# A change to a kernel

A Trainium2 kernel in raw Bass. Each change is traced through the code before it is run; then its result is given, and at the end why.

## The inputs

The reference program's inputs, by name, type and shape:

~~~text
x: float32 [32, 64, 128]
ctx_1024: float32 [32, 64, 128]
L0_xattn_Wq: float32 [128, 128]
L0_xattn_bq: float32 [128]
L0_xattn_Wk: float32 [128, 128]
L0_xattn_bk: float32 [128]
L0_xattn_Wv: float32 [128, 128]
L0_xattn_bv: float32 [128]
L0_xattn_Wo: float32 [128, 128]
L0_xattn_bo: float32 [128]
L0_ffn_w_gate: float32 [128, 8]
L0_ffn_w_g: float32 [8, 128, 176]
L0_ffn_w_u: float32 [8, 128, 176]
L0_ffn_w_d: float32 [8, 176, 128]
L1_xattn_Wq: float32 [128, 128]
L1_xattn_bq: float32 [128]
L1_xattn_Wk: float32 [128, 128]
L1_xattn_bk: float32 [128]
L1_xattn_Wv: float32 [128, 128]
L1_xattn_bv: float32 [128]
L1_xattn_Wo: float32 [128, 128]
L1_xattn_bo: float32 [128]
L1_ffn_gate_w: float32 [128, 8]
L1_ffn_W1: float32 [8, 128, 512]
L1_ffn_b1: float32 [8, 512]
L1_ffn_W2: float32 [8, 512, 128]
L1_ffn_b2: float32 [8, 128]
~~~

## The kernel

This version passes the check below. Parts that the changes do not touch are left out, as marked.

~~~python
import itertools
from contextlib import ExitStack
import numpy as np
import concourse.bass as bass
from concourse import mybir
F32 = mybir.dt.float32
F16 = mybir.dt.float16
BF16 = mybir.dt.bfloat16
U32 = mybir.dt.uint32
ALU = mybir.AluOpType
ACT = mybir.ActivationFunctionType
AX = mybir.AxisListType
P = 128
SEQ = 64
PER_TILE = P // SEQ
D = 128
HEADS = 16
HD = D // HEADS
# ... lines 19 to 23 left out
EXPERTS = 8
M0 = 176
M1 = 512
HID0 = EXPERTS * M0
STEPS0 = HID0 // P
STEPS1 = M1 // P
N0 = 4 * STEPS0
K0 = 2 * STEPS0
LAG0 = 3
G = 4
EPS = 1e-5
WSCALE = 1024.0
ASCALE = 16.0
ROW = D + 4
SLOTS = 2048
ST = 256
EARLY = 12
MT0 = 5
MT1 = 18
MT = MT0 + MT1
LOADS = 4
OUTS = 8
# ... lines 46 to 52 stand in the diff
def build(nc, a, out):
    tokens = a["x"].shape[0] * a["x"].shape[1]
    TILES = tokens // P
    GROUPS = TILES // G
    GT = G * P
    with ExitStack() as ctx:
        def sb(name, shape, dt):
            return ctx.enter_context(nc.sbuf_tensor(name, shape, dt))
        def sems(names, suffix=""):
            return {n: ctx.enter_context(nc.semaphore(n + suffix)) for n in names.split()}
        x = sb("x_res", [P, TILES, D], F32)
        mv = sb("mean_var", [P, TILES, 2], F32)
        rstd = sb("rstd", [P, TILES], F32)
        mv_now = sb("mv_now", [P, 2 * G, 2], F32)
        act_warm = sb("act_warm", [P, 2], F32)
        zero_eps = sb("zero_eps", [P, 2], F32)
        b1_now = sb("b1_now", [P, STEPS1, MT], F32)
        minus_half = sb("minus_half", [P, 1], F32)
# ... lines 71 to 75 left out
        expert_rows = sb("expert_rows", [P, HID0], F16)
# ... lines 77 to 94 left out
        b2_rows = sb("b2_rows", [P, EXPERTS, D], F16)
# ... lines 96 to 113 left out
        w0_flat = sb("w0", [P, 3 * 2 * HID0], F16)
        wg, wu, wd = (w0_flat[:, 2 * HID0 * n:2 * HID0 * (n + 1)].rearrange("p (i f) -> p i f", i=2) for n in range(3))
# ... lines 116 to 124 left out
        b2_raw = q_T[0:33, :, :].rearrange("p i n -> p (i n)").bitcast(F32)[:, 0:EXPERTS * D].rearrange("p (e d) -> p e d", e=EXPERTS)
        b2_hi = q_T[0:33, 1, 0:EXPERTS * D].rearrange("p (e d) -> p e d", e=EXPERTS)
        sums = keys[:, :, :, :].rearrange("p i j k -> p (i j k)").bitcast(F32)[:, 0:2 * TILES * D].rearrange("p (c t d) -> p c t d", c=2, d=D)
        filler = filler_rows[:, :].bitcast(U32).unsqueeze(1).broadcast_to([P, 2, 4 * ROW])
        passed = expert_rows[:, 0:2 * MT * EXPERTS].bitcast(F32).rearrange("p (t e) -> p t e", e=EXPERTS)
        weighed = expert_rows[:, 2 * MT * EXPERTS:4 * MT * EXPERTS].bitcast(F32).rearrange("p (t e) -> p t e", e=EXPERTS)
        w_stage0 = [w12_flat[:, :].bitcast(F32)[:, n * HID0:(n + 1) * HID0] for n in range(3)]
        area = sb("area", [P, 13136], F32)
        used = [0]
        def carve(shape, dt):
            n = int(np.prod(shape)) * (4 if dt == F32 else 2) // 4
# ... lines 136 to 162 left out
        combT = carve([tokens], F16)
# ... lines 164 to 174 left out
        comb = carve([TILES, EXPERTS], F32)
        comb_words = used[0]
        comb16 = carve([TILES, P], F16)
# ... lines 178 to 200 left out
        ys = [part[:, n, :, :] for part in (area[:, 6144:7168].rearrange("p (n h d) -> p n h d", n=4, h=2),
                                            fx[:, 2:4, :].rearrange("p g (m h d) -> p (g m) h d", m=2, h=2)) for n in range(4)]
        ps = ctx.enter_context(nc.psum_tensor("ps", [P, 8, 512], F32))
# ... lines 204 to 208 left out
        s = sems("ld_x0 ld_x1 ld_x2 ld_x3 ld_c0 ld_c1 ld_c2 ld_c3 ld_w0 ld_w1 ld_k ld_s col_ps cols ids ones wt_ps wt_hi wt_lo ct_ps ct_hi ct_lo "
                 "small_hi small_lo zero st agg ag rs out_d ch0_in ch_in0 ch_in1 ch_hi ch_lo init bv bo_ps bo b2")
        KV = sems("k_ps k_hi k_lo v_ps v_hi v_lo kd0 kd1 xh xt_ps xt q_ps q_hi q_lo", "_kv")
        A = sems("s_half s_ps mx mh ml mt_ps mt fold ex p_ps p_hi p_f p_lo p_lop o_ps rd on ot_ps ot y_ps res", "_a")
        F = [sems("xh xt_ps xt_hi lg_ps lg top idx ex pr up act hi lo down "
                  + ("gu xd xt_lo oh cb c16 ct_ps ct_a ct_d res t1 gt", "sa a16 rk_ps rk bs place tbl b1_ps b1 slots_ps xs_hi xs_lo gate y "
                     "tok nm wq sc ld0 ld1 ld2 ld3 so0 so1 so2 so3 so4 so5 so6 so7 sum0 sum1 sum2 sum3 add")[l], f"_f{l}") for l in range(2)]
# ... lines 216 to 241 left out
        def value_parts(j, h2):
            rows = slice(64 * h2, 64 * h2 + 64)
            f = ps[rows, 4 + j % 2, :].rearrange("p (s a h v) -> p s a h v", s=4, h=2, v=HD)[:, :, :, h2, :]
            hi, lo = (vals[rows, c, 2 * j:2 * j + 2, :, :, h2, 0:HD].rearrange("p t b a v -> p (t b) a v") for c in range(2))
            return hi, lo, f
        block = ctx.enter_context(nc.Block())
        @block.sync
        def _(sp):
# ... lines 250 to 259 left out
            def place_keys(l, part):
                n0, n1 = ((0, 1), (1, GROUPS))[part]
                r = slice(GT * n0, GT * n1)
# ... lines 263 to 265 left out
                for n in range(QUADS):
                    for j in range(QUAD):
                        rows = slice(32 * n + HD * j, 32 * n + HD * j + HD)
                        sp.dma_start(keys[rows, :, j, r], k_T[rows, :, r]).then_inc((KV["kd0"], KV["kd1"])[part], 16)
# ... lines 270 to 283 left out
            for dst, name in ((iota8, "iota8"), (expert_rows, "expert_rows"), (table, "table"), (before16, "before16"), (filler_rows, "filler")):
# ... lines 285 to 292 left out
            for n in range(FILLS):
                r = slice(EXPERTS * SLOTS // FILLS * n, EXPERTS * SLOTS // FILLS * (n + 1))
# ... lines 295 to 298 left out
            for r in (0, 32):
                sp.dma_start(b2_raw[r:r + 1, :, :], a["L1_ffn_b2"].rearrange("(o e) d -> o e d", o=1)).then_inc(s["b2"], 16)
# ... lines 301 to 306 left out
            sp.dma_start(b1_rows, a["L1_ffn_b1"]).then_inc(s["b2"], 16)
            q = F[1]
            sp.wait_ge(q["tbl"], 2)
            rows = [sp.value_load(row_i[0:1, j:j + 1], min_val=0, max_val=EXPERTS * SLOTS) for j in range(LOADS)]
            sp.wait_ge(q["sa"], 2 * 16 * EARLY)
            for j in range(MT):
# ... lines 313 to 315 left out
                if j >= LOADS:
                    sp.wait_ge(q["slots_ps"], j - LOADS + 1)
                    sp.wait_ge(q["gate"], j - LOADS + 1)
                    rows.append(sp.value_load(row_i[0:1, j:j + 1], min_val=0, max_val=EXPERTS * SLOTS))
                row = rows[j]
# ... lines 321 to 333 left out
        def _(act):
# ... lines 335 to 337 left out
            def weights_high(l):
                act.wait_ge(s["wt_ps"], l + 1)
                nc.scalar.activation(wq32[:, l, :], ps[:, 6, 0:P], ACT.Copy, scale=ASCALE).then_inc(s["wt_hi"], 1)
                nc.scalar.activation(wo32[:, l, :], ps[:, 6, 3 * P:4 * P], ACT.Copy, scale=ASCALE).then_inc(s["wt_hi"], 1)
                nc.scalar.activation(wT[:, 0, 4 * l + 1:4 * l + 4, :], ps[:, 6, P:4 * P].rearrange("p (a b) -> p a b", a=3),
                                     ACT.Copy, scale=ASCALE).then_inc(s["wt_hi"], 1)
# ... lines 344 to 348 left out
            def values_high(l, j):
                act.wait_ge(KV["v_ps"], 2 * GROUPS * l + j + 1)
                for h2 in range(2):
                    hi, lo, f = value_parts(j, h2)
                    nc.scalar.activation(hi, f, ACT.Copy).then_inc(KV["v_hi"], 1)
            def turned_queries(l, g):
# ... lines 355 to 357 left out
                nc.scalar.activation(xT32[:, g % 2, :], ps[:, 6, :], ACT.Copy).then_inc(KV["xt"], 1)
# ... lines 359 to 363 left out
            def split_high(n):
                c, r = n // 4, slice(n % 4 * HID0 // 4, (n % 4 + 1) * HID0 // 4)
                act.wait_ge(s["ch0_in"], 16 * 3)
                nc.scalar.activation(w_out[c][:, 0, r], w_stage0[c][:, r], ACT.Copy, scale=WSCALE).then_inc(s["ch_hi"], 1)
            def attention(l):
                q = A
                def step(t):
# ... lines 371 to 374 left out
                    if alive(t + 1):
                        act.wait_ge(q["p_ps"], 2 * T + 3)
                        positive_wait(act, q["o_ps"], T)
                        nc.scalar.activation(pT[:, (t + 1) % 2, 0, 0:4, :], ps[:, 4, :].rearrange("p (a b) -> p a b", a=4),
                                             ACT.Copy).then_inc(q["p_hi"], 1)
                    if alive(t + 2):
                        act.wait_ge(q["mt_ps"], T + 3)
                        positive_wait(act, q["fold"], 2 * T + 2)
                        nc.scalar.activation(m_T[:, t % 2, :], m_bank, ACT.Copy).then_inc(q["mt"], 1)
                    if alive(t + 1):
                        act.wait_ge(q["p_ps"], 2 * T + 4)
                        nc.scalar.activation(pT[:, (t + 1) % 2, 0, 4:8, :], ps[:, 5, :].rearrange("p (a b) -> p a b", a=4),
                                             ACT.Copy).then_inc(q["p_hi"], 1)
                    if alive(t - 1):
                        act.wait_ge(q["ot_ps"], T)
                        positive_wait(act, q["y_ps"], T - 2)
                        nc.scalar.activation(oT[:, (t - 1) % 2, :], ps[:, 7, 0:P], ACT.Copy).then_inc(q["ot"], 1)
                    if l == 1 and alive(t - 3):
                        turned_rows(t - 3)
                    if alive(t + 2):
                        for h in range(2):
                            act.wait_ge(q["fold"], 2 * T + 5 + h)
                            positive_wait(act, q["p_ps"], 2 * T + 1 + h)
                            nc.scalar.activation(probs[:, t % 2, h * HALF:(h + 1) * HALF], ps[:, 2 * (t % 2) + h, :], ACT.Exp,
                                                 scale=float(HD) ** -0.5 / ASCALE ** 2).then_inc(q["ex"], 1)
                    if alive(t + 1):
                        positive_wait(act, q["p_lop"], T)
                        nc.scalar.activation(p_f[:, (t + 1) % 2, :], ps[:, 5, :], ACT.Copy).then_inc(q["p_f"], 1)
# ... lines 403 to 413 left out
            def rows_normalise(j):
                act.wait_ge(F[1]["nm"], j + 1)
                nc.scalar.activation(rows32[:, j, 0:D], x[:, j, :], ACT.Identity, bias=shift[:, j:j + 1], scale=rstd[:, j:j + 1]).then_inc(F[1]["xh"], 1)
            def turned_rows(j):
                q = F[1]
                act.wait_ge(q["xt_ps"], j + 1)
                positive_wait(act, q["lg_ps"], j - 1)
                nc.scalar.activation(xT_now[:, j % 2, :], ps[:, 6, 3 * P:4 * P], ACT.Copy).then_inc(q["xt_hi"], 1)
            def routing_high(q, p):
                t0, t1 = PARTS[p]
                act.wait_ge(q["xt_ps"], p + 1)
                nc.scalar.activation(xTa[:, 0, t0 * P:t1 * P], ps[:, part_bank[p], 0:(t1 - t0) * P], ACT.Copy).then_inc(q["xt_hi"], 1)
            def sort_rows():
                q = F[1]
                for t in range(TILES + 1, TILES + 4):
                    if alive(t - 2):
                        rows_normalise(t - 2)
                    if alive(t - 3):
                        turned_rows(t - 3)
# ... lines 433 to 447 stand in the diff
                nc.scalar.activation(prob[:, :, 1], diff, ACT.Exp).then_inc(q["ex"], 1)
                nc.scalar.activation(act_warm[:, l:l + 1], minus_half[:, :], ACT.Silu)
            def experts0():
                q = F[0]
                for n in range(N0 + 1):
                    if n < N0:
                        act.wait_ge(q["gu"], n + 1)
                        positive_wait(act, q["gt"], n - 3)
                        nc.scalar.activation(act_f[:, n % 4, :], ps[:, n % 2, :], ACT.Silu, scale=1 / WSCALE).then_inc(q["act"], 1)
                    if n >= 1:
# ... lines 458 to 463 stand in the diff
                    if n % K0 in CHUNK_STEPS:
                        c = 4 * (n // K0) + CHUNK_STEPS.index(n % K0)
                        act.wait_ge((s["ch_in0"], s["ch_in1"])[c % 2], 16 * (c // 2 + 1))
                        nc.scalar.activation(w12[:, 0, c, :], w_stage[:, c % 2, :], ACT.Copy, scale=WSCALE).then_inc(s["ch_hi"], 1)
            def experts1():
                q = F[1]
                def slots_high(j):
                    act.wait_ge(q["slots_ps"], j + 1)
                    positive_wait(act, q["up"], 2 * j - 2)
                    nc.scalar.activation(xs_T[:, j % 2, 0, :], ps[:, 4 + j % 2, 0:ST], ACT.Copy).then_inc(q["xs_hi"], 1)
                def weigh(j):
                    act.wait_ge(q["down"], j + 1)
                    positive_wait(act, SO[j % OUTS], 32 * (j // OUTS))
                    nc.scalar.activation(ys[j % OUTS], ps[:, 6 + j % 2, 0:ST].rearrange("p (h d) -> p h d", h=2), ACT.Copy,
                                         scale=1 / WSCALE).then_inc(q["y"], 1)
                def first_biases(part):
                    t0, t1 = ((0, MT0), (MT0, MT))[part]
                    act.wait_ge(q["b1_ps"], part + 1)
                    if part == 1:
                        act.wait_ge(q["down"], 3)
                    nc.scalar.activation(b1_now[:, :, t0:t1], ps[:, (3, 6)[part], ST:ST + STEPS1 * (t1 - t0)].rearrange("p (f j) -> p f j", f=STEPS1),
                                         ACT.Copy).then_inc(q["b1"], 1)
# ... lines 486 to 489 left out
                for j in range(MT):
                    if j == MT0:
                        act.wait_ge(q["b1"], 2)
                    for u in range(2):
                        n = 2 * j + u
                        act.wait_ge(q["up"], n + 1)
                        positive_wait(act, q["lo"], n - 3)
                        for f in range(2):
                            nc.scalar.activation(act_f[:, n % 4, f * ST:(f + 1) * ST], ps[:, n % 4, f * ST:(f + 1) * ST], ACT.Gelu,
                                                 bias=b1_now[:, 2 * u + f, j:j + 1], scale=1 / WSCALE).then_inc(q["act"], 1)
# ... lines 500 to 513 left out
                for g in range(GROUPS):
                    act.wait_ge(SUM[g], 32)
                    for t in range(G * g, G * g + G):
                        nc.scalar.activation(sums[:, 1, t, :], sums[:, 1, t, :], ACT.Copy, scale=prob[:, t, 1:2]).then_inc(q["wq"], 1)
            weights_high(0)
            act.wait_ge(s["col_ps"], 1)
            nc.scalar.activation(cols[:, :], ps[:, 5, 0:P], ACT.Copy)
            nc.scalar.activation(bias16[:, :], ps[:, 5, N_B1:N_B1 + 6], ACT.Copy, scale=ASCALE).then_inc(s["cols"], 1)
            act.wait_ge(s["cols"], 1)
            act.wait_ge(s["zero"], 3)
            def context_high(g):
                act.wait_ge(s["ct_ps"], g + 1)
                nc.scalar.activation(ctx_T[:, 0, g * GT:(g + 1) * GT], ps[:, g % 2, :], ACT.Copy).then_inc(s["ct_hi"], 1)
# ... lines 527 to 557 left out
        def _(pool):
# ... lines 559 to 562 left out
            nc.gpsimd.memset(comb16.rearrange("p t c -> p (t c)").bitcast(F32), 0.0).then_inc(s["zero"], 1)
            nc.gpsimd.memset(every16[:, :], 1.0).then_inc(s["zero"], 1)
            nc.gpsimd.memset(b2_rows[:, :, :].rearrange("p e d -> p (e d)").bitcast(F32), 0.0).then_inc(s["zero"], 1)
            def rstds(t, width, n, slot=0):
                pool.wait_ge(s["agg"], n + width)
                nc.gpsimd.tensor_tensor(mv[:, bass.ds(t, width), :], mv_now[:, slot:slot + width, :],
                                        zero_eps[:, :].unsqueeze(1).broadcast_to([P, width, 2]), ALU.add).then_inc(s["ag"], width)
                pool.wait_ge(s["ag"], n + width)
                nc.gpsimd.tensor_tensor(rstd[:, bass.ds(t, width)], mv[:, bass.ds(t, width), 1:2].rearrange("p a o -> p (a o)"),
                                        minus_half[:, 0:1].broadcast_to([P, width]), ALU.pow).then_inc(s["rs"], width)
            def row_normalise(l, t):
                pool.wait_ge(s["rs"], 2 * l * TILES + G * (t // G + 1))
                nc.gpsimd.tensor_scalar(fx[:, row_slot(l, t // G), (t % G) * P:(t % G + 1) * P], x[:, t, :], mv[:, t, 0:1], rstd[:, t:t + 1],
                                        ALU.subtract, ALU.mult).then_inc(KV["xh"], 1)
# ... lines 577 to 580 left out
            def attention(l):
                q = A
                def step(t):
                    T = TILES * l + t
                    if l == 1 and alive(t - 2):
                        j = t - 2
                        pool.wait_ge(s["ag"], j + 3 * TILES + 1)
                        nc.gpsimd.tensor_tensor(rstd[:, j:j + 1], mv[:, j, 1:2], minus_half[:, 0:1], ALU.pow).then_inc(s["rs"], 1)
                    if l == 0 and alive(t - 2):
                        j = t - 2
                        rstds(j, 1, j + TILES, j % 2)
                        if j < POOL_ROWS:
                            pool.wait_ge(s["rs"], j + (2 * l + 1) * TILES + 1)
                            nc.gpsimd.tensor_scalar(rows_now[j // G][:, j % G * P:(j % G + 1) * P], x[:, j, :], mv[:, j, 0:1], rstd[:, j:j + 1],
                                                    ALU.subtract, ALU.mult).then_inc(F[l]["xh"], 1)
                    if alive(t + 3):
# ... lines 597 to 603 left out
                        nc.gpsimd.tensor_tensor(m_lo, m4, m_hi, ALU.subtract).then_inc(q["ml"], 1)
                    if alive(t + 1):
                        pool.wait_ge(q["p_f"], T + 2)
                        pool.wait_ge(q["p_hi"], 2 * T + 4)
                        positive_wait(pool, q["o_ps"], T)
                        nc.gpsimd.tensor_tensor(pT[:, (t + 1) % 2, 1, 4:8, :].rearrange("p a b -> p (a b)"), p_f[:, (t + 1) % 2, :],
                                                pT[:, (t + 1) % 2, 0, 4:8, :].rearrange("p a b -> p (a b)"), ALU.subtract).then_inc(q["p_lop"], 1)
                    if l == 1 and TILES // 2 <= t <= TILES:
                        scatter(t - TILES // 2)
                pool.wait_ge(KV["q_ps"], GROUPS * (l + 1))
                for t in range(-3, TILES + 2):
                    step(t)
            def scatter(t):
                q = F[1]
                if t == 0:
                    pool.wait_ge(q["tok"], 1)
                pool.wait_ge(q["place"], next(p for p, (t0, t1) in enumerate(SORT_PARTS) if t0 <= t < t1) + 1)
                pool.wait_ge(q["xh"], t + 1)
# ... lines 622 to 644 stand in the diff
                if g >= 1 and 1 <= k <= G:
                    row_normalise(1, G * (g - 1) + k - 1)
            rstds(TILES - G, G, 3 * TILES - G)
            for t in range(TILES - G, TILES):
                row_normalise(1, t)
            pool.wait_ge(s["init"], 16 * (5 + FILLS + 1))
            nc.gpsimd.tensor_copy(rows32[:, :, D + 2], token_id).then_inc(F[1]["tok"], 1)
            attention(1)
            q = F[1]
            for t in range(TILES // 2 + 1, TILES):
                scatter(t)
            for j in range(MT):
                pool.wait_ge(q["gate"], j + 1)
                pool.wait_ge(q["y"], j + 1)
                for h in range(2):
                    nc.gpsimd.indirect_dma_start(out=expert_sums, out_offset=bass.IndirectOffsetOnAxis(ap=to_row[:, j, h:h + 1], axis=0),
                                                 in_=ys[j % OUTS][:, h, :], in_offset=None).then_inc(SO[j % OUTS], 16)
        @block.vector
        def _(dve):
# ... lines 664 to 676 left out
            def weights_low(l):
                dve.wait_ge(s["wt_hi"], 3 * l + 3)
                nc.vector.scalar_tensor_tensor(wT[:, 1, 4 * l + 1:4 * l + 4, :].rearrange("p a b -> p (a b)"), ps[:, 6, P:4 * P], ASCALE,
                                               wT[:, 0, 4 * l + 1:4 * l + 4, :].rearrange("p a b -> p (a b)"),
                                               ALU.mult, ALU.subtract).then_inc(s["wt_lo"], 1)
            def value_bias_columns():
                for l in range(2):
                    nc.vector.tensor_copy(bv_cols[:, l, 0, 0:64:32], bias16[:, 3 * l + 2:3 * l + 3].broadcast_to([P, 2])).then_inc(s["bv"], 1)
                dve.wait_ge(s["bv"], 2)
                for l in range(2):
                    nc.vector.tensor_tensor(bv_cols[:, l, 1, 0:64:32], bias16[:, 3 * l + 2:3 * l + 3].broadcast_to([P, 2]), bv_cols[:, l, 0, 0:64:32],
                                            ALU.subtract).then_inc(s["bv"], 1)
            def output_bias():
# ... lines 690 to 697 left out
                nc.vector.tensor_tensor(bias_rows[32:33, :, :], bias_sum[32:33, :, :], bias_hi[32:33, :, :], ALU.subtract).then_inc(s["bo"], 1)
# ... lines 699 to 708 left out
            def constant_parts():
                dve.wait_ge(s["zero"], 2)
                for h2 in range(2):
                    r = slice(64 * h2, 64 * h2 + 64)
# ... lines 713 to 715 left out
            def small_operands():
                nc.vector.tensor_scalar(gate_w[:, 0, 0, :], gate_raw[:, 0, :], WSCALE, None, ALU.mult).then_inc(s["small_hi"], 1)
                dve.wait_ge(s["small_hi"], 1)
                nc.vector.scalar_tensor_tensor(gate_w[:, 0, 1, :], gate_raw[:, 0, :], WSCALE, gate_w[:, 0, 0, :],
                                               ALU.mult, ALU.subtract).then_inc(s["small_lo"], 1)
            def keys_low(l, g):
                dve.wait_ge(KV["k_hi"], GROUPS * l + g + 1)
                r = slice(g * GT, (g + 1) * GT)
                nc.vector.scalar_tensor_tensor(k_T[:, 1, r], ps[:, 2 + g % 2, :], bias16[:, 3 * l + 1:3 * l + 2], k_T[:, 0, r],
                                               ALU.add, ALU.subtract).then_inc(KV["k_lo"], 1)
            def values_low(l, j):
                for h2 in range(2):
                    dve.wait_ge(KV["v_hi"], 4 * GROUPS * l + 2 * j + h2 + 1)
                    hi, lo, f = value_parts(j, h2)
                    nc.vector.tensor_tensor(lo, f, hi, ALU.subtract).then_inc(KV["v_lo"], 1)
            def queries_low(l, g):
                dve.wait_ge(KV["q_hi"], GROUPS * l + g + 1)
                r = slice(g * GT, (g + 1) * GT)
                nc.vector.scalar_tensor_tensor(q_T[:, 1, r], ps[:, 7, :], bias16[:, 3 * l:3 * l + 1], q_T[:, 0, r],
                                               ALU.add, ALU.subtract).then_inc(KV["q_lo"], 1)
            def attention(l):
# ... lines 737 to 751 left out
                def row_shift(t):
                    dve.wait_ge(s["rs"], t + 3 * TILES + 1)
                    nc.vector.scalar_tensor_tensor(shift[:, t:t + 1], mv_now[:, t % 2, 0:1], -1.0, rstd[:, t:t + 1],
                                                   ALU.mult, ALU.mult).then_inc(F[1]["nm"], 1)
                def step(t):
# ... lines 757 to 765 left out
                    if alive(t - 1):
# ... lines 767 to 771 left out
                        for b in range(PER_TILE):
                            rows = slice(64 * b, 64 * b + 64)
                            nc.vector.tensor_tensor(
                                o_n[rows, u, :].rearrange("p (a h v) -> p a h v", h=2, v=HD), o[rows, :, b, :, 0:HD],
                                rden[rows, u, :].rearrange("p (a h o) -> p a h o", h=2, o=1).broadcast_to([64, PAIRS, 2, HD]),
# ... lines 777 to 781 left out
                    if alive(t + 1):
                        dve.wait_ge(q["p_hi"], 2 * T + 3)
                        positive_wait(dve, q["o_ps"], T)
                        nc.vector.tensor_tensor(pT[:, (t + 1) % 2, 1, 0:4, :].rearrange("p a b -> p (a b)"), ps[:, 4, :],
                                                pT[:, (t + 1) % 2, 0, 0:4, :].rearrange("p a b -> p (a b)"), ALU.subtract).then_inc(q["p_lo"], 1)
# ... lines 787 to 833 left out
            def choose(i):
                q = F[1]
                t0, t1 = SORT_PARTS[i]
                r, n = slice(t0, t1), t1 - t0
# ... lines 838 to 849 left out
                nc.vector.tensor_tensor(pick[:, r, :, :], iota8[:, :].unsqueeze(1).unsqueeze(1).broadcast_to([P, n, 2, EXPERTS]),
                                        rows32[:, r, D:D + 2].unsqueeze(3).broadcast_to([P, n, 2, EXPERTS]), ALU.is_equal).then_inc(q["rk"], 1)
                dve.wait_ge(q["rk"], next(rank_steps))
                nc.vector.tensor_tensor(chosen16[:, r, :], pick[:, r, 0, :], pick[:, r, 1, :], ALU.add).then_inc(q["a16"], 1)
            def locate(i):
                q = F[1]
                t0, t1 = SORT_PARTS[i]
                r, n = slice(t0, t1), t1 - t0
                dve.wait_ge(q["rk_ps"], i + 1)
                base = first_row if i == 0 else bases[:, i % 2, :]
                nc.vector.tensor_tensor(ranked[:, 0:n, :], ps[:, 7, 352:352 + n * EXPERTS].rearrange("p (t e) -> p t e", e=EXPERTS),
                                        base.unsqueeze(1).broadcast_to([P, n, EXPERTS]), ALU.add).then_inc(q["rk"], 1)
                nc.vector.tensor_tensor(bases[:, (i + 1) % 2, :], ps[:, 7, 384:392], base, ALU.add).then_inc(q["bs"], 1)
                dve.wait_ge(q["rk"], next(rank_steps))
                nc.vector.tensor_tensor(picked[:, 0:n, :, :], pick[:, r, :, :], ranked[:, 0:n, :].unsqueeze(2).broadcast_to([P, n, 2, EXPERTS]),
# ... lines 865 to 870 left out
            def sort_rows():
# ... lines 872 to 875 left out
                nc.vector.tensor_tensor(diff, top_v[:, :, 1], top_v[:, :, 0], ALU.subtract).then_inc(q["pr"], 1)
# ... lines 877 to 884 left out
            over_e = lambda ap, n: ap.unsqueeze(1).broadcast_to([P, n, EXPERTS])
            over_t = lambda ap, n: ap.unsqueeze(2).broadcast_to([P, n, EXPERTS])
            def whole_tiles():
                q = F[1]
                nc.vector.tensor_tensor(spans, counts.unsqueeze(2).broadcast_to([P, EXPERTS, 8]),
                                        multiples.unsqueeze(1).broadcast_to([P, EXPERTS, 8]), ALU.is_gt).then_inc(q["rk"], 1)
# ... lines 891 to 893 left out
            def last_tiles(number):
                q = F[1]
                nc.vector.tensor_tensor(spans, upto, number.unsqueeze(1).broadcast_to([P, EXPERTS, EXPERTS]), ALU.mult).then_inc(q["rk"], 1)
# ... lines 897 to 919 left out
            def early_counts():
                q = F[1]
                nc.vector.scalar_tensor_tensor(counts, bases[:, 0, :], 1.0 - ST, first_row, ALU.add, ALU.subtract).then_inc(q["rk"], 1)
# ... lines 923 to 926 left out
            def early_tiles():
                q = F[1]
                last_tiles(tiles_of)
                nc.vector.tensor_tensor(begin, ends, tiles_of, ALU.subtract).then_inc(q["rk"], 1)
                dve.wait_ge(q["rk"], next(rank_steps))
                tile_experts(0, MT0)
            def early_rows():
# ... lines 934 to 937 left out
                nc.vector.scalar_tensor_tensor(done[:, 0:EXPERTS], ends, float(MT0), begin, ALU.min, ALU.subtract).then_inc(q["rk"], 1)
                dve.wait_ge(q["rk"], next(rank_steps))
                nc.vector.tensor_tensor(done_step, done[:, 1:EXPERTS + 1], done[:, 0:EXPERTS], ALU.subtract).then_inc(q["rk"], 1)
# ... lines 941 to 943 left out
            def late_table():
                q = F[1]
                nc.vector.tensor_tensor(counts, bases[:, len(SORT_PARTS) % 2, :], first_row, ALU.subtract).then_inc(q["rk"], 1)
                dve.wait_ge(q["rk"], next(rank_steps))
                whole_tiles()
                nc.vector.tensor_tensor(left, tiles_of, done[:, 0:EXPERTS], ALU.subtract).then_inc(q["rk"], 1)
                dve.wait_ge(q["rk"], next(rank_steps))
                nc.vector.tensor_tensor(begin, left, done_step, ALU.subtract).then_inc(q["rk"], 1)
# ... lines 952 to 955 left out
            def chunk0_low(n):
                c, r = n // 4, slice(n % 4 * HID0 // 4, (n % 4 + 1) * HID0 // 4)
                dve.wait_ge(s["ch_hi"], n + 1)
                nc.vector.scalar_tensor_tensor(w_out[c][:, 1, r], w_stage0[c][:, r], WSCALE, w_out[c][:, 0, r],
                                               ALU.mult, ALU.subtract).then_inc(s["ch_lo"], 1)
            def routing(l):
# ... lines 962 to 968 left out
                nc.vector.tensor_tensor(diff, top_v[:, :, 1], top_v[:, :, 0], ALU.subtract).then_inc(q["pr"], 1)
                dve.wait_ge(q["idx"], TILES)
                nc.vector.tensor_copy(top_f, top_i[:, :, 0:2]).then_inc(q["idx"], 1)
                dve.wait_ge(q["idx"], TILES + 1)
                dve.wait_ge(s["init"], 80)
                for c in range(2):
                    nc.vector.tensor_tensor(one_hot[:, c, :, :], iota8[:, :].unsqueeze(1).broadcast_to([P, TILES, EXPERTS]),
                                            top_f[:, :, c:c + 1].broadcast_to([P, TILES, EXPERTS]), ALU.is_equal).then_inc(q["oh"], 1)
                dve.wait_ge(q["ex"], 1)
                nc.vector.tensor_scalar(diff, prob[:, :, 1], 1.0, None, ALU.add).then_inc(q["pr"], 1)
                dve.wait_ge(q["pr"], 2)
                nc.vector.reciprocal(prob[:, :, 0], diff).then_inc(q["pr"], 1)
                dve.wait_ge(q["pr"], 3)
                nc.vector.tensor_tensor(prob[:, :, 1], prob[:, :, 1], prob[:, :, 0], ALU.mult).then_inc(q["pr"], 1)
                dve.wait_ge(q["pr"], 4)
                dve.wait_ge(q["oh"], 2)
                for c in range(2):
                    nc.vector.tensor_tensor(one_hot[:, c, :, :], one_hot[:, c, :, :],
                                            prob[:, :, c:c + 1].broadcast_to([P, TILES, EXPERTS]), ALU.mult).then_inc(q["oh"], 1)
# ... lines 988 to 996 stand in the diff
                nc.vector.tensor_copy(combT[:, 0:tokens // 2], half_bank[6]).then_inc(q["ct_d"], 1)
            def activated(n):
                q = F[0]
                dve.wait_ge(q["act"], n + 1)
                nc.vector.scalar_tensor_tensor(act_f[:, n % 4, :], ps[:, 2 + n % 2, :], 1 / WSCALE, act_f[:, n % 4, :],
                                               ALU.mult, ALU.mult).then_inc(q["t1"], 1)
            def normalise(l, t):
                dve.wait_ge(s["rs"], t + (1 + (2 * l + 1) * TILES))
                nc.vector.tensor_scalar(rows_now[t // G][:, t % G * P:(t % G + 1) * P], x[:, t, :], mv[:, t, 0:1], rstd[:, t:t + 1],
                                        ALU.subtract, ALU.mult).then_inc(F[l]["xd"], 1)
            def rank(q, p):
                t0, t1 = PARTS[p]
                dve.wait_ge(q["lg_ps"], p + 1)
                nc.vector.tensor_scalar(logits[:, t0:t1, :], ps[:, part_bank[p], 0:(t1 - t0) * EXPERTS].rearrange("p (t e) -> p t e", e=EXPERTS),
                                        1 / WSCALE, None, ALU.mult).then_inc(q["lg"], 1)
                dve.wait_ge(q["lg"], p + 1)
                for t in range(t0, t1):
# ... lines 1014 to 1017 left out
            def low(q, p):
                t0, t1 = PARTS[p]
                dve.wait_ge(q["xt_hi"], p + 1)
                nc.vector.tensor_tensor(xTa[:, 1, t0 * P:t1 * P], ps[:, part_bank[p], 0:(t1 - t0) * P], xTa[:, 0, t0 * P:t1 * P],
                                        ALU.subtract).then_inc(q["xt_lo"], 1)
            def experts0():
                q = F[0]
                nc.vector.memset(wait_carrier[:, :], 0.0).then_inc(q["res"], 1)
                for n in range(N0):
# ... lines 1027 to 1029 left out
                    positive_wait(dve, q["lo"], n - 3)
                    dve.wait_ge(q["up"], n + 1)
                    nc.vector.tensor_tensor(gated[:, n % 4, :], ps[:, 4 + n % 2, :], act_f[:, n % 4, :], ALU.mult).then_inc(q["gt"], 1)
                    for h in range(2):
                        if (n - h) % K0 in CHUNK_STEPS:
                            c = 4 * ((n - h) // K0) + CHUNK_STEPS.index((n - h) % K0)
                            dve.wait_ge(s["ch_hi"], PIECES + c + 1)
                            r = slice(h * M1, (h + 1) * M1)
                            nc.vector.scalar_tensor_tensor(w12[:, 1, c, r], w_stage[:, c % 2, r], WSCALE, w12[:, 0, c, r],
                                                           ALU.mult, ALU.subtract).then_inc(s["ch_lo"], 1)
                    if n > STEPS0 and (n - 4) % STEPS0 == 0:
                        residual0(n // STEPS0 - 1)
            def residual0(g):
                q = F[0]
                dve.wait_ge(q["down"], STEPS0 * (g + 1))
                nc.vector.scalar_tensor_tensor(
                    x[:, G * g:G * g + G, :].rearrange("p t d -> p (t d)"), ps[:, 6 + g % 2, :], 1 / WSCALE,
# ... lines 1047 to 1056 left out
            def experts1():
                q = F[1]
                def arrive(j):
                    m = j % LOADS
                    dve.wait_ge(q["xs_hi"], j + 1)
                    nc.vector.tensor_tensor(xs_T[:, j % 2, 1, :], ps[:, 4 + j % 2, 0:ST], xs_T[:, j % 2, 0, :], ALU.subtract).then_inc(q["xs_lo"], 1)
# ... lines 1063 to 1071 left out
                for j in range(MT):
                    for u in range(2):
# ... lines 1074 to 1078 left out
                        nc.vector.tensor_tensor(hid1[:, n % 8, 1, :], act_f[:, n % 4, :], hid1[:, n % 8, 0, :], ALU.subtract).then_inc(q["lo"], 1)
# ... lines 1080 to 1095 left out
            def context_low(g):
                dve.wait_ge(s["ct_hi"], g + 1)
                r = slice(g * GT, (g + 1) * GT)
                nc.vector.tensor_tensor(ctx_T[:, 1, r], ps[:, g % 2, :], ctx_T[:, 0, r], ALU.subtract).then_inc(s["ct_lo"], 1)
# ... lines 1100 to 1136 left out
        def _(pe):
# ... lines 1138 to 1156 left out
            def project_keys(l, g):
# ... lines 1158 to 1160 left out
                if l == 1 and g < 2:
                    pe.wait_ge(F[0]["gt"], N0 - 1 + g)
                r = slice(g * GT, (g + 1) * GT)
# ... lines 1164 to 1194 left out
            def attention(l):
# ... lines 1196 to 1199 left out
                def step(t):
# ... lines 1201 to 1235 left out
                    if alive(t + 2):
                        v = t % 2
                        pe.wait_ge(q["mt"], T + 3)
                        for h in range(2):
                            r = slice(64 * h, 64 * h + 64)
# ... lines 1241 to 1279 left out
                def scores(t, v, odd):
                    for first, i in ((0, 0), (0, 1), (2, 0), (0, 2), (2, 1), (2, 2)):
                        n = first + odd
                        rows = slice(32 * n, 32 * n + 32)
                        qi, ki = ((0, 0), (0, 1), (1, 0))[i]
                        for b in range(PER_TILE):
                            tok = slice(P * t + SEQ * b, P * t + SEQ * b + SEQ)
                            mm = pe.matmul(ps[64 * b:64 * b + 64, 2 * v + n // 2, HALF // 2 * odd:HALF // 2 * (odd + 1)].rearrange("p (j k) -> p j k", j=QUAD),
                                           q_T[rows, qi, tok], keys[rows, ki, :, tok], start=(odd == 0 and i == 0), stop=False, skip_group_check=True)
# ... lines 1289 to 1343 left out
            def part_logits(l, p):
# ... lines 1345 to 1348 left out
                for t in range(t0, t1):
                    r = slice(t * P, (t + 1) * P)
# ... lines 1351 to 1353 left out
            def routing(l):
# ... lines 1355 to 1363 left out
                pe.wait_ge(q["c16"], 2)
                for t in range(TILES):
                    c = (t % 8) * P
                    mm = pe.transpose(half_bank[6 + t // 8][:, c:c + P], comb16[:, t, :], ident16[:, :])
                    if t % 8 == 7:
                        mm.then_inc(q["ct_ps"], 1)
            def down(dst, h, w, first, last):
                for t in range(G):
                    r = slice(t * P, (t + 1) * P)
                    mm = three(dst[:, r], (h[:, 0, r], h[:, 1, r]), w, start=first and t == 0, stop=last, skip_group_check=True)
                return mm
            def place0(n):
                i, k = divmod(n, K0)
                f = slice((k % STEPS0) * P, (k % STEPS0 + 1) * P)
                tok = slice(1024 * i + GT * (k // STEPS0), 1024 * i + GT * (k // STEPS0) + GT)
                return i, k, f, tok
            def gate_up(n):
                i, k, f, tok = place0(n)
                xs = (xTa[:, 0, tok], xTa[:, 1, tok])
# ... lines 1383 to 1400 stand in the diff
                        j = n - LAG0
                        pe.wait_ge(q["lo"], j + 1)
                        g, f = divmod(j, STEPS0)
                        if f == 0 and g >= 2:
# ... lines 1405 to 1410 stand in the diff
                    pe.wait_ge(LD[j % LOADS], 16 * (j // LOADS + 1))
                    positive_wait(pe, q["xs_lo"], j - 1)
                    for h in range(2):
                        mm = pe.transpose(ps[:, 4 + j % 2, h * P:(h + 1) * P], slots32[:, j % LOADS, h, 0:D], ident[:, :])
                    mm.then_inc(q["slots_ps"], 1)
                def first_biases(part):
                    t0, t1 = ((0, MT0), (MT0, MT))[part]
                    pe.wait_ge(q["tbl"], 3 * part + 3)
                    for f in range(STEPS1):
                        c = ST + f * (t1 - t0)
                        mm = pe.matmul(ps[:, (3, 6)[part], c:c + t1 - t0], b1_rows[:, f * P:(f + 1) * P], own_e[0:EXPERTS, t0:t1], start=True, stop=True)
                    mm.then_inc(q["b1_ps"], 1)
                def up(j, e):
                    pe.wait_ge(q["xs_lo"], j + 1)
                    for u in range(2):
                        n = 2 * j + u
                        positive_wait(pe, q["act"], 2 * (n - 3))
                        for f2 in range(2):
                            f = 2 * u + f2
                            fs = slice(f * P, (f + 1) * P)
                            mm = three(ps[:, n % 4, f2 * ST:(f2 + 1) * ST], (w1[:, 0, e, fs], w1[:, 1, e, fs]),
                                       (xs_T[:, j % 2, 0, :], xs_T[:, j % 2, 1, :]))
                        mm.then_inc(q["up"], 1)
                def down(j, e):
                    positive_wait(pe, q["y"], j - 1)
                    if j == 2:
                        first_biases(1)
                    dst = [ps[:, 6 + j % 2, h * P:(h + 1) * P] for h in range(2)]
                    for h in range(2):
                        pe.matmul(dst[h], two_rows[:, :], b2_rows[:, e, :], start=(h == 0), stop=False, skip_group_check=True)
                    for f in range(STEPS1):
                        n = 2 * j + f // 2
                        if f % 2 == 0:
                            pe.wait_ge(q["lo"], n + 1)
                        w = (w2[:, 0, e, f, :], w2[:, 1, e, f, :])
                        for h in range(2):
                            r = slice((2 * (f % 2) + h) * P, (2 * (f % 2) + h + 1) * P)
                            mm = three(dst[h], (hid1[:, n % 8, 0, r], hid1[:, n % 8, 1, r]), w,
                                       start=False, stop=(f == STEPS1 - 1), skip_group_check=True)
# ... lines 1450 to 1456 stand in the diff
                turn(1)
                pe.wait_ge(q["b1"], 1)
                for j in range(MT + 2):
                    if j < MT:
                        if j + 1 == MT0:
                            pe.wait_ge(q["tbl"], 4)
                        if j + 1 < MT:
                            experts.append(pe.value_load(expert_i[0:1, j + 1:j + 2], min_val=0, max_val=EXPERTS - 1))
                        up(j, experts[j])
                        if j + 2 < MT:
                            turn(j + 2)
                    if j >= 2:
                        down(j - 2, experts[j - 2])
            transpose_weights(0)
            pe.wait_ge(s["ld_k"], 16 * 6)
            pe.transpose(ps[:, 5, 0:P], col_raw[:, :], ident[:, :]).then_inc(s["col_ps"], 1)
            transpose_context(0)
            transpose_context(1)
# ... lines 1475 to 1483 left out
            attention(0)
            routing(0)
            experts0()
            project_keys(1, 2)
            project_keys(1, 3)
            pe.wait_ge(F[0]["res"], GROUPS)
            turn_queries(1, 0)
            for g in range(GROUPS):
                project_values(1, VALUES_AT[g][0])
                if g == 0:
                    pe.wait_ge(F[0]["res"], GROUPS + 1)
                project_queries(1, g)
                for j in VALUES_AT[g][1:]:
                    project_values(1, j)
                if g + 1 < GROUPS:
                    turn_queries(1, g + 1)
            attention(1)
            sort_rows()
# ... lines 1502 to 1509 stand in the diff
    lane = np.arange(P)[:, None]
    table[:, 0:16] = SLOTS + 16 * lane + np.arange(16)
    table[:, 16:24] = ST * np.arange(8)
    table[:, 24] = lane[:, 0]
    table[:, 25:25 + MT] = np.arange(MT)
    table[:, 48:48 + 2 * MT] = 2 * SLOTS + P * np.arange(2 * MT) + lane
    table[:, 96:160] = (np.arange(8)[None, :] <= np.arange(8)[:, None]).reshape(-1)
    table[:, 160:168] = SLOTS * np.arange(8)
    table[:, 168:168 + MT] = ST * np.arange(MT)
    fill = np.zeros((P, 4, ROW), np.float32)
    fill[:, :, D:D + 2] = 255
    fill[:, :, D + 2] = 2 ** 20
    earlier = (lane < np.arange(P)[None, :]).astype(np.float16)
    p, c = np.arange(P)[:, None], np.arange(HALF)[None, :]
    minus = -((p % 32 < 2 * QUAD) & (p // 32 % 2 == c // (HALF // 2)) & (p % QUAD == c // SEQ % QUAD)).astype(np.float16)
    return {"minus_ones": minus, "table": table, "filler": fill.reshape(P, 4 * ROW), "before16": earlier, "ident": np.eye(P, dtype=np.float32), "expert_rows": rows, "two_rows": two,
            "iota8": np.broadcast_to(np.arange(EXPERTS, dtype=np.float32), (P, EXPERTS)).copy()}
def kernel(**inputs):
# ... lines 1528 to 1531 left out
    for name, value in {**inputs, **constants()}.items():
        v = np.ascontiguousarray(value)
# ... lines 1534 to 1539 left out
~~~

## The check

Each version is built for the chip and then run in the instruction-level simulator with its race detector on. The run must end, and the outputs must be finite and agree with the reference within bounds. A version can fail by a data race, a semaphore race, a deadlock, NaN or inf, wrong values, a read of memory that it has not written, or a refusal by the build. The simulator fills memory that was never written with NaN and refuses most reads of bytes that still belong to an earlier tile. The race detector takes semaphore waits and drains, with what follows from them, as order. Queue order serves between TensorE's matmuls and transposes, except in the row-tile case below; on another engine it does not order a compute instruction's write after an earlier compute instruction's read, whatever the distance. It also counts as data races, when nothing orders them, two engines on one PSUM bank and 32-partition quadrant, reads included; two matmuls from different row tiles of one tiling mode into one bank and quadrant; and two Pool instructions in which different Q7 cores both read or both write the same 16 partitions, the cores being counted from each operand's start partition. A wait on an engine's compute instruction covers its earlier compute instructions. Most reads of SBUF or PSUM bytes last written under another tensor's name are refused, padding included.

## Change 1, to the kernel above

~~~diff
--- before.py
+++ after.py
@@ -46,7 +46,8 @@
 FILLS = 16
 SORT_PARTS = ((0, 4), (4, 8), (8, 10), (10, EARLY), (EARLY, 14), (14, 15), (15, 16))
 TABLE = 192
-HI_ROW, LO_ROW = 0, 32
+HI_ROW, LO_ROW = 0, 8
+GATE_ROWS = 32
 def positive_wait(eng, sem, value):
     if not isinstance(value, int) or value > 0:
         eng.wait_ge(sem, value)
@@ -433,15 +434,17 @@
                 act.wait_ge(q["pr"], 1)
                 nc.scalar.activation(prob[:, :, 1], diff, ACT.Exp).then_inc(q["ex"], 1)
                 nc.scalar.activation(act_warm[:, 1:2], minus_half[:, :], ACT.Gelu)
-            def output_bias_rows():
-                act.wait_ge(s["b2"], 32)
-                nc.scalar.activation(b2_rows[0:1, :, :], b2_raw[0:1, :, :], ACT.Copy, scale=WSCALE)
-                nc.scalar.activation(b2_hi[32:33, :, :], b2_raw[32:33, :, :], ACT.Copy, scale=WSCALE).then_inc(s["b2"], 1)
-                act.wait_ge(s["b2"], 33)
-                nc.scalar.activation(b2_raw[32:33, :, :], b2_raw[32:33, :, :], ACT.Copy, scale=WSCALE).then_inc(s["b2"], 1)
+            def output_bias_rows(part):
+                if part == 0:
+                    act.wait_ge(s["b2"], 32)
+                    nc.scalar.activation(b2_rows[0:1, :, :], b2_raw[0:1, :, :], ACT.Copy, scale=WSCALE)
+                if part == 1:
+                    nc.scalar.activation(b2_hi[32:33, :, :], b2_raw[32:33, :, :], ACT.Copy, scale=WSCALE).then_inc(s["b2"], 1)
+                if part == 2:
+                    act.wait_ge(s["b2"], 33)
+                    nc.scalar.activation(b2_raw[32:33, :, :], b2_raw[32:33, :, :], ACT.Copy, scale=WSCALE).then_inc(s["b2"], 1)
             def routing(l):
                 q = F[l]
-                output_bias_rows()
                 routing_high(q, 3)
                 routing_high(q, 4)
                 act.wait_ge(q["pr"], 1)
@@ -458,6 +461,8 @@
                         act.wait_ge(q["gt"], n)
                         positive_wait(act, q["down"], n - 4)
                         nc.scalar.activation(hid[:, (n - 1) % 4, 0, :], gated[:, (n - 1) % 4, :], ACT.Copy).then_inc(q["hi"], 1)
+                    if n in (5, 6, 7):
+                        output_bias_rows(n - 5)
                     if n == 3:
                         act.wait_ge(q["ct_ps"], 2)
                         nc.scalar.activation(combT[:, tokens // 2:tokens], half_bank[7], ACT.Copy).then_inc(q["ct_a"], 1)
@@ -622,23 +627,23 @@
                 for c in range(2):
                     nc.gpsimd.indirect_dma_start(out=sorted_rows, out_offset=bass.IndirectOffsetOnAxis(ap=place[:, t, c:c + 1], axis=0),
                                                  in_=rows32[:, t, :].bitcast(U32), in_offset=None).then_inc(q["sa"] if t < EARLY else q["sc"], 16)
-            def output_bias_rows():
-                pool.wait_ge(s["rs"], 2 * TILES)
+            def output_bias_rows(half):
+                r = slice(half * EXPERTS // 2, (half + 1) * EXPERTS // 2)
                 pool.wait_ge(s["b2"], 34)
-                nc.gpsimd.tensor_tensor(b2_rows[32:33, :, :], b2_raw[32:33, :, :], b2_hi[32:33, :, :], ALU.subtract).then_inc(s["b2"], 1)
-                pool.wait_ge(s["b2"], 35)
+                nc.gpsimd.tensor_tensor(b2_rows[32:33, r, :], b2_raw[32:33, r, :], b2_hi[32:33, r, :], ALU.subtract).then_inc(s["b2"], 1)
             pool.wait_ge(s["zero"], 4)
             pool.wait_ge(s["ones"], 2)
             for g in range(GROUPS):
                 rstds(G * g, G, G * g, g % 2 * G)
                 queries_normalise(g)
             attention(0)
-            output_bias_rows()
             q = F[0]
             for n in range(N0):
                 pool.wait_ge(q["hi"], n + 1)
                 nc.gpsimd.tensor_tensor(hid[:, n % 4, 1, :], gated[:, n % 4, :], hid[:, n % 4, 0, :],
                                         ALU.subtract).then_inc(q["lo"], 1)
+                if n in (8, 9):
+                    output_bias_rows(n - 8)
                 g, k = divmod(n - 6, STEPS0)
                 if g >= 1 and k == 0:
                     rstds(G * (g - 1), G, G * (g - 1) + 2 * TILES)
@@ -988,9 +993,11 @@
                 dve.wait_ge(q["oh"], 4)
                 nc.vector.tensor_tensor(comb, one_hot[:, 0, :, :], one_hot[:, 1, :, :], ALU.add).then_inc(q["cb"], 1)
                 dve.wait_ge(q["cb"], 1)
-                nc.vector.tensor_copy(comb16[:, :, HI_ROW:HI_ROW + EXPERTS], comb).then_inc(q["c16"], 1)
+                twice = comb.unsqueeze(2).broadcast_to([P, TILES, 2, EXPERTS])
+                rows = comb16[:, :, 0:2 * GATE_ROWS].rearrange("p t (b c) -> p t b c", b=2)
+                nc.vector.tensor_copy(rows[:, :, :, HI_ROW:HI_ROW + EXPERTS], twice).then_inc(q["c16"], 1)
                 dve.wait_ge(q["c16"], 1)
-                nc.vector.tensor_tensor(comb16[:, :, LO_ROW:LO_ROW + EXPERTS], comb, comb16[:, :, HI_ROW:HI_ROW + EXPERTS],
+                nc.vector.tensor_tensor(rows[:, :, :, LO_ROW:LO_ROW + EXPERTS], twice, rows[:, :, :, HI_ROW:HI_ROW + EXPERTS],
                                         ALU.subtract).then_inc(q["c16"], 1)
                 activated(0)
                 dve.wait_ge(q["ct_ps"], 1)
@@ -1383,18 +1390,23 @@
                 positive_wait(pe, F[0]["gt"], n - 1)
                 three(ps[:, k % 2, :], (wg[:, 0, f], wg[:, 1, f]), xs)
                 three(ps[:, 2 + k % 2, :], (wu[:, 0, f], wu[:, 1, f]), xs).then_inc(F[0]["gu"], 1)
+            def spread_gates(n):
+                q = F[0]
+                if n == K0:
+                    pe.wait_ge(q["ct_a"], 1)
+                positive_wait(pe, q["gt"], n)
+                for b in range(2):
+                    _, k, f, tok = place0(n + b)
+                    rows = slice(GATE_ROWS * b, GATE_ROWS * b + GATE_ROWS)
+                    pe.matmul(ps[:, 4 + k % 2, :], expert_rows[rows, f], combT[rows, tok], start=True, stop=True).then_inc(q["up"], 1)
             def experts0():
                 q = F[0]
                 pe.wait_ge(q["ct_d"], 1)
+                spread_gates(0)
                 for n in range(N0 + LAG0):
                     if n < N0:
-                        _, k, f, tok = place0(n)
                         if n >= 2:
                             gate_up(n)
-                        if n == K0:
-                            pe.wait_ge(q["ct_a"], 1)
-                        positive_wait(pe, q["gt"], n - 1)
-                        pe.matmul(ps[:, 4 + k % 2, :], expert_rows[:, f], combT[:, tok], start=True, stop=True).then_inc(q["up"], 1)
                     elif n > N0:
                         project_keys(1, n - N0 - 1)
                     if n >= LAG0:
@@ -1405,6 +1417,8 @@
                             pe.wait_ge(q["res"], g)
                         down(ps[:, 6 + g % 2, :], hid[:, j % 4, :, :],
                              (wd[:, 0, f * P:(f + 1) * P], wd[:, 1, f * P:(f + 1) * P]), f == 0, f == STEPS0 - 1).then_inc(q["down"], 1)
+                    if n % 2 == 0 and 2 <= n < N0:
+                        spread_gates(n)
             def experts1():
                 q = F[1]
                 def turn(j):
@@ -1450,7 +1464,7 @@
                     mm.then_inc(q["down"], 1)
                 pe.wait_ge(q["tbl"], 1)
                 pe.wait_ge(s["ch_lo"], PIECES + 2 * len(chunks))
-                pe.wait_ge(s["b2"], 51)
+                pe.wait_ge(s["b2"], 52)
                 experts = [pe.value_load(expert_i[0:1, 0:1], min_val=0, max_val=EXPERTS - 1)]
                 first_biases(0)
                 turn(0)
@@ -1502,8 +1516,9 @@
             experts1()
 def constants():
     rows = np.zeros((P, HID0), np.float16)
-    for r in (HI_ROW, LO_ROW):
-        rows[r + np.arange(HID0) // M0, np.arange(HID0)] = 1
+    for b in range(2):
+        for r in (HI_ROW, LO_ROW):
+            rows[GATE_ROWS * b + r + np.arange(HID0) // M0, np.arange(HID0)] = 1
     two = np.zeros((P, P), np.float16)
     two[[0, 32]] = 1
     table = np.zeros((P, TABLE), np.float32)
~~~

### Trace

1. Hunks in order.
- `LO_ROW` 32 → 8, new `GATE_ROWS = 32`.
- ScalarE `output_bias_rows(part)` is split in three and leaves `routing`; it touches `b2_raw`, `b2_hi` (views of `q_T`), `b2_rows`, `s["b2"]`.
- ScalarE `experts0` calls it at n = 5, 6, 7.
- Pool `output_bias_rows(half)`: two subtracts; the waits `rs >= 2*TILES` and `b2 >= 35` are dropped; calls at n = 8, 9.
- VectorE writes `comb16` columns 0:8, 8:16, 32:40, 40:48 from a broadcast `comb`.
- TensorE `spread_gates(n)`: two K=32 matmuls into banks 4 and 5, wait `gt >= n`, called before the loop and at even n.
- `pe.wait_ge(s["b2"], 51)` → 52.
- `expert_rows` constant: ones at rows 0–7, 8–15, 32–39, 40–47.

2. Constants. HID0 = 1408, STEPS0 = 11, N0 = 44, K0 = 22, TILES = 16 (from `SORT_PARTS`). `comb16` is [128, 16, 128] fp16, zeroed by Pool's memset. `rows` is [P, 16, 2, 32]; b = 1 starts at column 32. After the transposes `combT` rows 0:32 and 32:64 each hold high part, low part, then 16 zeros. `expert_rows` has the same pattern in both blocks, so each K=32 product is hi + lo of expert `col // M0`, as before. Both VectorE operands have three free dimensions and start at partition 0. The subtract follows `c16 >= 1`, and `c16` still ends at 2. Values agree.

3. Two row tiles: same bank? b = 0 uses partitions 0:32, b = 1 uses 32:64, for both operands. For even n, k = n mod 22 is even, so b = 0 writes bank 4 and b = 1 bank 5. The Trainium skill, PSUM — Partial Sum Buffer, says different row tiles must not be in one bank at once; here each tile keeps its own bank. The neighbouring `three` and `down` matmuls are full-array ones on banks 0–3 and 6–7. The pair (22, 23) reads `tok` from 1024 and is preceded by the `ct_a` wait; pair (0, 1) follows `ct_d`. f and tok are per b: pair (10, 11) gives f = 10, tok 0:512 and f = 0, tok 512:1024, both in the half covered by `ct_d`.

4. Bank reuse against VectorE. `gated(n)` reads bank `4 + n % 2` after `up >= n + 1` and raises `gt` to n + 1. `spread_gates(n)` overwrites banks read by `gated(n-2)` and `gated(n-1)`; `gt >= n` covers both. `up` reaches n + 1, n + 2 in order; the last call, n = 42, gives 44. `gated(n)` on bank 4 beside the bank 5 matmul is a different bank. Ordered.

5. Deadlock? `spread_gates(n)` stands at the end of trip n and needs `gated(n-1)`, which needs `up >= n` (from `spread_gates(n-2)`, or the call before the loop) and `lo >= n-4`. `gate_up(n)` waits `gt >= n-1`. Trip 2: `gate_up(2)` waits gt 1, `spread_gates(2)` waits gt 2, both from pair (0, 1). Trip 3: `gate_up(3)` gt 2; `down(0)` needs lo 1, from hi 1, from gt 1. Trip 4: `gate_up(4)` gt 3 needs up 3, issued at trip 2. Trip 43: gt 42 needs up 42, issued at trip 40. The `activated` calls in VectorE's loop (lines 1027–1029) are left out; they depend on `gu`, issued earlier in each trip than the spread. No cycle in the printed lines.

6. Counts on `s["b2"]`. Sync: two `b2_raw` DMAs give 32; ScalarE parts 1 and 2 give 33, 34; Pool gives 35, 36; the `b1_rows` DMA gives 52. The new wait of 52 matches the total, and only the full set of increments reaches it.

7. Can the `b1_rows` DMA's 16 meet a lower wait? Pool waits `b2 >= 34`, ScalarE 32 and 33. The waits ahead of `sp.dma_start(b1_rows, ...)` (lines 301–306) are left out. In the old code Pool's `b2 >= 35` had passed before its first `lo`. In the new code the waits sit at trips 5–9 of `experts0`. The next printed Sync line waits on `F[1]["tbl"]`, and the old code also needed this DMA after Pool's waits, but which wait precedes it is unseen. If it is released before trip 9, the waits 32–34 are ambiguous. The printed lines do not settle this.

8. Removed `rs >= 2*TILES` on Pool. It ordered the subtract after Pool's last `rstds`. The subtract now comes after `pool.wait_ge(q["hi"], 9)`, which descends from `gated(8)`, the matmuls and the normalised rows, whose `normalise` waits on `rs`. The buffers are also disjoint from `mv`, `rstd`. Covered.

9. Pool neighbours and the Q7 rule. The subtract has all operands starting at partition 32, one partition. Counted from the start partition, core 0 serves partition 32. The `lo` instruction starts at partition 0, where core 2 serves 32–47. The check counts a race when two Pool instructions have different cores both reading or both writing the same 16 partitions. Sequence at n = 8: wait `hi >= 9`; `lo(8)` reads `gated`, `hid` and writes `hid` on all 128 partitions; wait `b2 >= 34`; subtract half 0 on partition 32. Does `b2 >= 34` cover `lo(8)`? The 34th increment is ScalarE's part 2 at n = 7, after its waits `gt >= 7` and `down >= 3`. `gated(6)` waits `lo >= 3`; `down(2)` waits `lo >= 3`. So only `lo(0..2)` are ordered ahead; `lo(3)` to `lo(8)` are not. Core 2 in `lo(8)` and core 0 in the subtract both read and both write partitions 32–47 with no wait between.

10. The other side. After half 0, trip 9 waits `hi >= 10` and issues `lo(9)`. Nothing on ScalarE, VectorE or TensorE has waited on `b2 >= 35`; the only such wait was the removed Pool line. The old code fenced the subtract on both sides, `rs >= 2*TILES` before and `b2 >= 35` after, waits on Pool's own instructions that protect no shared bytes and so fit exactly this rule. The Trainium skill, GPSIMD Engine Reference, warns that consecutive Pool instructions are no barrier between Q7 cores. Both fences are gone, and the pair is unordered on every schedule.

11. Remaining: `b2_raw`, `b2_hi` alias `q_T`. Layer 1's query writes follow `res >= GROUPS + 1`, after `down(43)`, after `lo(43)`, which covers Pool's earlier subtracts and, through `hi`, ScalarE's parts. Part 1 follows part 0's wait on the same queue; part 2's in-place write waits 33. The two halves use the same core and disjoint columns. No space grows.

12. Weighing. TensorE and VectorE changes close (steps 2–5). The semaphore ambiguity of step 7 is possible only, resting on unseen lines. The Pool core conflict between `lo(8)` and the subtract on partition 32 follows from printed lines and holds on every schedule; the only doubt is whether the rule needs overlapping bytes, and its wording names partitions. The forecast is a data race at n = 8 of Pool's expert loop.

Verdict before the run: it fails with a data race (chance of passing: 15 in 100).

### Result

The version failed with a data race.

~~~text
RaceCondition: Serialization hazard (Pool instruction with Q7 core 2 reading SBUF partitions 32-47 then Pool instruction with Q7 core 0 reading SBUF partitions 32-47): the earlier instruction is Pool instruction #140 and engine Pool is only synchronized with Pool instructions through #137 when the current instruction issues; two Q7 cores both reading, or both writing, the same 16 SBUF partitions at the same time can corrupt data and hang the Pool engine (seen on trn2 hardware). Make the Pool engine wait for the earlier instruction's completion before it issues the current one.
Earlier instruction:
I-2376 :  PL TensorTensor wait:S[hi_f0]>=9 out=[dt.float16@area_set+8704:[[26272, 128], [1, 512]]] in=[dt.float32@area_set+2048:[[13136, 128], [1, 512]], dt.float16@area_set+8192:[[26272, 128], [1, 512]]] op=AluOpType.subtract  update:S[lo_f0]++1
Current instruction:
I-2378 :  PL TensorTensor wait:S[b2]>=34 out=[dt.float16@b2_rows_set+32768:[[1024, 1], [1, 512]]] in=[dt.float32@q_T_set+65536:[[2048, 1], [1, 512]], dt.float16@q_T_set+133120:[[4096, 1], [1, 512]]] op=AluOpType.subtract  update:S[b2]++1
~~~

## Trying a fix

Step 9 found this: #140 is `lo(8)` (I-2376, core 2) and I-2378 is the half 0 subtract (core 0); `b2 >= 34` leaves Pool synchronized with itself only through #137. Step 10 names the other edge, each subtract before the next `lo`. Both edges need a Pool wait, for both halves.

~~~diff
--- before.py
+++ after.py
@@ -630,6 +630,8 @@
             def output_bias_rows(half):
                 r = slice(half * EXPERTS // 2, (half + 1) * EXPERTS // 2)
+                pool.wait_ge(F[0]["lo"], 9 + half)
                 pool.wait_ge(s["b2"], 34)
                 nc.gpsimd.tensor_tensor(b2_rows[32:33, r, :], b2_raw[32:33, r, :], b2_hi[32:33, r, :], ALU.subtract).then_inc(s["b2"], 1)
+                pool.wait_ge(s["b2"], 35 + half)
             pool.wait_ge(s["zero"], 4)
             pool.wait_ge(s["ones"], 2)
~~~

`lo >= 9` and `lo >= 10` finish the full-width instruction before each subtract; `b2 >= 35` and `b2 >= 36` finish each subtract before the next Pool instruction. All four counts come from instructions already issued, so no cycle arises, and the total of 52 stays. The remaining risk is the `b1_rows` DMA: its 16 share `b2`, and the waits ahead of it are left out. It likely comes late enough, since the earlier kernel also waited for 35. Chance of passing: 80 in 100.

The patched version passed the check.

The run confirms both edges together, though the patched version was not run on a chip. The four waits cure the fault; neither edge nor half was tested alone. They give up any overlap of Q7 cores between each subtract and its Pool neighbours, and the halves stay in the loop. The forecast guessed at left-out lines with "likely comes late enough"; the run drew no semaphore race there, which does not show those lines.

## Why change 1 failed

The rule comes from the check and the message: two Pool instructions may not have different Q7 cores both reading, or both writing, the same 16 partitions unordered, the cores counted from the operand's start partition.

Before the change one subtract ran ahead of the loop, between `rs >= 2 * TILES` and `b2 >= 35`: completion waits on Pool's own earlier and current work.

The message reports that this can corrupt data and hang the Pool engine on trn2.

The trace in hindsight. Step 9 decided it, naming the exact pair and cores. It holds one false count: "only `lo(0..2)` are ordered ahead; `lo(3)` to `lo(8)` are not". `hi >= 9` follows ScalarE's `gu >= 10`, and that follows TensorE's `lo >= 6`, so `lo(0..5)` are ordered and only `lo(6..8)` are not. This fits the message's #137, three short of #140. The result settles step 12's doubt: disjoint bytes, both read, suffice. Step 10's trailing pair, half 0 against `lo(9)`, was not run alone; the patched version closes it with `35 + half`. Step 7 rested on left-out Sync lines; the patched version keeps ScalarE's waits 32 and 33 and Pool's 34, and draws no semaphore race in the simulator. Step 5 rested partly on left-out VectorE lines, and the passing run shows no deadlock.

To carry over. When a Pool instruction is moved among others whose operands start at other partitions, count the Q7 cores from each start partition. Where different cores would both read or both write the same 16 partitions, check that a wait, direct or through another engine's semaphores, orders the later instruction after the earlier one's completion. Check the neighbours on both sides, even where no bytes are shared.
